# A change to a kernel

A Trainium2 kernel in raw Bass. Each change is traced through the code before it is run; then its result is given, and at the end why.

## The inputs

From the reference program:

~~~python
kernel_name = 'mk_recurrent_d1_jaxref_r8_b679c6'
~~~

The reference program's inputs, by name, type and shape:

~~~text
L0_attn_x: float32 [2, 2048, 128]
L0_attn_Wq: float32 [128, 1024]
L0_attn_Wk: float32 [128, 1024]
L0_attn_Wv: float32 [128, 1024]
L0_attn_Wb: float32 [128, 8]
L0_attn_Wa: float32 [128, 8]
L0_attn_Wo: float32 [1024, 128]
L0_attn_ln1_w: float32 [128]
L0_attn_ln1_b: float32 [128]
L0_attn_ln2_w: float32 [128]
L0_attn_ln2_b: float32 [128]
L0_attn_W1: float32 [128, 512]
L0_attn_b1: float32 [512]
L0_attn_W2: float32 [512, 128]
L0_attn_b2: float32 [128]
L0_ffn_gate_weight: float32 [32, 128]
L0_ffn_e_score_correction_bias: float32 [32]
L0_ffn_experts_gate_up: float32 [32, 128, 128]
L0_ffn_experts_down: float32 [32, 128, 64]
L0_ffn_shared_gate_w: float32 [128, 128]
L0_ffn_shared_up_w: float32 [128, 128]
L0_ffn_shared_down_w: float32 [128, 128]
~~~

## The kernel

This version passes the check below. Parts that the changes do not touch are left out, as marked.

~~~python
from contextlib import ExitStack
import numpy as np
import concourse.bass as bass
from concourse import mybir
ALU = mybir.AluOpType
ACT = mybir.ActivationFunctionType
F32 = mybir.dt.float32
BF16 = mybir.dt.bfloat16
I32 = mybir.dt.int32
AX_X = mybir.AxisListType.X
P = 128
HALF = 4
W4 = HALF * P
HP = P // 2
QP = P // 4
# ... lines 16 to 22 stand in the diff
MB = 4
LAGB = 3
# ... lines 25 to 27 left out
def nth(i, part=1, of=1):
    return of * i + part
def build(nc, x, wqkv, wba, wo, ln1, ln2, w1, b1, w2, b2, gate_t, ecb, wd, sh_gu, sh_down,
          c_ident, c_incl, c_after, c_level, c_eye, c_restart, c_slot, out):
    B, T, D = x.shape
    H = wo.shape[1]
    F = w1.shape[1]
    FB = F // P
    E = gate_t.shape[1]
    I = HP
    EG = E // NG
    HALVES = H // HALF
    STEPS = T // P
    TILES = B * STEPS
    GROUPS = TILES * HALVES
    CHUNKS = TILES // CHUNK
# ... lines 44 to 64 left out
    with ExitStack() as ctx:
        def sb(name, shape, dt=F32):
            return ctx.enter_context(nc.sbuf_tensor(name, shape, dt))
        def ps(name):
            return ctx.enter_context(nc.psum_tensor(name, [P, W4], F32))
        def dram(name, shape, dt=F32):
            return nc.dram_tensor(name, shape, dt, kind="Internal").ap()
# ... lines 72 to 84 left out
        ident = sb("ident", [P, P])
        incl = sb("incl", [P, P])
        after = sb("after", [P, P])
        level = sb("level", [P, P])
# ... lines 89 to 96 stand in the diff
        xn = sb("xn", [P, TILES, P])
        stat = sb("stat", [P, TILES, 6])
# ... lines 99 to 102 left out
        beta = sb("beta", [P, TILES, H])
        la = sb("la", [P, TILES, H])
        dec = sb("dec", [P, 3, TILES, H])
# ... lines 106 to 111 stand in the diff
        place = [0]
        def here(n):
            at = place[0]
            place[0] += n
            assert place[0] <= REGION, place[0]
            return region[:, at:at + n]
        n0 = here(2 * CHUNK * P).rearrange("p (a j d) -> p a j d", a=2, j=CHUNK)
        xnT = here(CHUNK * P).rearrange("p (j d) -> p j d", j=CHUNK)
        nTc = here(CHUNK * P).rearrange("p (j d) -> p j d", j=CHUNK)
        place[0] = KEEP
# ... lines 122 to 127 stand in the diff
        sfc = here(NT * E).rearrange("p (t e) -> p t e", t=NT)
        gmx = here(NT * NG).rearrange("p (t e) -> p t e", t=NT)
# ... lines 130 to 157 left out
        row = sb("row", [P, TILES, TOPK], I32)
# ... lines 159 to 183 left out
        qk = sb("qk", [P, 2, 2, W4])
        ssq = sb("ssq", [P, 2 * HALF])
        rn = sb("rn", [P, 3, 2 * HALF])
# ... lines 187 to 201 stand in the diff
        blkP = sb("blkP", [NQ, BASE, BASE])
        base = sb("base", [P, 2, HALVES, HALF, P])
        blocks_dram = dram("blocks_scratch", (NK, H, BASE, BASE))
        inverted_dram = dram("inverted_scratch", (NK, 2 * H, BASE * BASE))
        Wt = sb("Wt", [P, 2, W4])
        Tm = sb("Tm", [P, W4])
        Qm = sb("Qm", [P, W4])
        S = sb("S", [P, B, H, P])
        R = sb("R", [P, W4])
        U = sb("U", [P, W4])
        OT = sb("OT", [P, 2, W4])
# ... lines 213 to 224 left out
        psA = [ps("psA0"), ps("psA1")]
        psB = [ps("psB0"), ps("psB1")]
# ... lines 227 to 229 left out
        psLM = [psM, psL]
        Z0 = CHUNK * E
        def sem(name):
            return ctx.enter_context(nc.semaphore(name))
# ... lines 234 to 236 left out
        constants_ready = sem("constants_ready")
        passed = sem("passed")
        x_in = [sem(f"x_in{k}") for k in range(CHUNKS)]
# ... lines 240 to 286 left out
        kdec_ready = sem("kdec_ready")
# ... lines 288 to 307 stand in the diff
        W_done = sem("W_done")
        T_ready = sem("T_ready")
        W_ready = sem("W_ready")
# ... lines 311 to 365 left out
        def heads(t, n=HALF):
            return t.rearrange("p (h d) -> p h d", h=n)
        def along(t, n):
            return t.unsqueeze(len(t.shape)).to_broadcast([*t.shape, n])
        def across(t, n):
            return t.unsqueeze(1).to_broadcast([t.shape[0], n, t.shape[1]])
        def tile(s):
            return s // 2
# ... lines 374 to 382 left out
        def alive(s, total=GROUPS):
            return 0 <= s < total
# ... lines 385 to 393 left out
        def _(sp):
# ... lines 395 to 401 left out
                sp.dma_start(nT[:, t % 4, :], nT_dram[t]).then_inc(nT_in[t % 4], 16)
# ... lines 403 to 415 stand in the diff
                    sp.dma_start(blocks_dram[k].rearrange("h j i -> j h i"),
                                 MA[c, r:r + 2, :, 0, c].rearrange("j g h i -> j (g h) i")).then_inc(blocks_out, 16)
# ... lines 418 to 420 left out
            def inverses_in_place(t):
                sp.wait_ge(block_steps, nth(t, 2 * BASE, 2 * BASE))
                for a in range(2):
                    sp.dma_start(inverted_dram[:, a * H:(a + 1) * H, :],
# ... lines 425 to 431 stand in the diff
                                 inverted_dram[k].rearrange("n (j i) -> j n i", j=BASE)).then_inc(base_ready, 16)
# ... lines 433 to 490 left out
            for c in range(1, CHUNKS):
# ... lines 492 to 494 left out
            sp.dma_start(b2_sb[:], b2.partition_broadcast(P)).then_inc(weights, 16)
            sp.dma_start(ecb_sb[:], ecb.partition_broadcast(P)).then_inc(weights, 16)
            spill_nT(0)
# ... lines 498 to 504 stand in the diff
                t = tile(s - 2)
# ... lines 506 to 510 left out
                for f in finals_at(s - 2):
# ... lines 512 to 517 stand in the diff
                    if q is not None:
                        load_experts(q)
# ... lines 520 to 523 left out
                if s + 1 < CHUNKS:
                    spill_nT(s + 1)
                if s == min(3, CHUNKS):
                    sp.wait_ge(n0_turned, CHUNKS)
                    sp.wait_ge(logits_done, CHUNKS)
                    sp.wait_ge(nT_out, 16 * CHUNKS)
# ... lines 530 to 535 left out
                    load_rows(nb)
                if qa is not None:
# ... lines 538 to 543 stand in the diff
                    store_s(ft)
                for f in finals_at(s + 1):
# ... lines 546 to 553 left out
        def _(pe):
            def chunk_T(c):
# ... lines 556 to 559 left out
                for j in range(CHUNK):
                    last = nc.tensor.transpose(psB[j // HALF][:, (j % HALF) * P:(j % HALF + 1) * P], xn[:, c * CHUNK + j, :], ident[:])
                last.then_inc(xn_turned, 1)
                for j in range(CHUNK):
                    last = nc.tensor.transpose(psC[j // HALF][:, (j % HALF) * P:(j % HALF + 1) * P], n0[:, c % 2, j, :], ident[:])
                last.then_inc(n0_turned, 1)
# ... lines 566 to 572 stand in the diff
                last.then_inc(logits_done, 1)
                pe.wait_ge(nTc_ready, nth(c, 2, 2))
                for j in range(CHUNK):
                    last = nc.tensor.matmul(bank[:, Z0 + j * NZ:Z0 + (j + 1) * NZ], nTc[:, j, :], wba_sb[:], start=True, stop=True)
                last.then_inc(z_done, 1)
            def cum(c):
                pe.wait_ge(logalpha_ready, nth(c))
                bank = psLM[c % 2]
                n = CHUNK * H
                rhs = la[:, c * CHUNK:(c + 1) * CHUNK, :].rearrange("p t h -> p (t h)")
                nc.tensor.matmul(bank[:, Z0:Z0 + n], ones[:], rhs, start=True, stop=True)
                nc.tensor.matmul(bank[:, Z0 + 2 * n:Z0 + 3 * n], incl[:], rhs, start=True, stop=True)
# ... lines 585 to 591 stand in the diff
                nc.tensor.matmul(psM[:, 0:E], onesb[:], chosen[:, 17 + TILES - 1, :], start=False, stop=True).then_inc(counts_done, 1)
            def ranks(hh):
# ... lines 594 to 599 left out
                nc.tensor.matmul(psM[:, 0:NT * E], earlier[:], chosen[:, 17 + hh * NT:17 + (hh + 1) * NT, :].rearrange("p t e -> p (t e)"),
                                 start=False, stop=True).then_inc(ranks_done, 1)
            def begin():
                pe.wait_ge(early_weights, n_early)
                pe.wait_ge(constants_ready, 2)
# ... lines 605 to 608 left out
            def project(s, what, bank):
                half = s % 2
                return nc.tensor.matmul(psA[bank][:], nT[:, tile(s) % 4, :],
                                        wqkv_sb[:, what, half * W4:(half + 1) * W4], start=True, stop=True)
            def project_qk(s):
                pe.wait_ge(nT_in[tile(s) % 4], nth(tile(s) // 4, 16, 16))
                if alive(s - 1):
                    pe.wait_ge(MA_ready, nth(s - 1, 1, 2))
                project(s, 0, 0).then_inc(q_done, 1)
                if alive(s - 1):
                    pe.wait_ge(MA_ready, nth(s - 1, 2, 2))
# ... lines 620 to 623 left out
            def turn_hat(which, bank):
                for h in range(HALF):
                    last = nc.tensor.transpose(psA[bank][:, h * P:(h + 1) * P], hat[:, which, h * P:(h + 1) * P], ident[:])
                return last
            def turn_kq(s):
                pe.wait_ge(hats_ready, nth(s, 1, 2))
                pe.wait_ge(k_ready, nth(s))
                turn_hat(0, 1).then_inc(k_turned, 1)
# ... lines 632 to 649 stand in the diff
                    nc.tensor.matmul(psA[part][:, j * 2 * P:j * 2 * P + P], kT[:, r, c], kT[:, r, c], start=True, stop=True)
                    last = nc.tensor.matmul(psA[part][:, j * 2 * P + P:(j + 1) * 2 * P], kT[:, r, c], qT[:, c], start=True, stop=True)
                last.then_inc(products_done, 1)
            def first_P(s):
                pe.wait_ge(base_ready, nth(tile(s), 16 * NK, 16 * NK))
                if alive(s - 1):
                    pe.wait_ge(W_ready, nth(s - 1, NW, NW))
                for h in range(HALF):
                    last = nc.tensor.matmul(psB[0][:, h * P:(h + 1) * P], MA[:, s % 4, h, 0, :], base[:, 0, s % 2, h, :], start=True, stop=True)
                last.then_inc(P_done, 1)
            def first_T(s):
# ... lines 661 to 664 left out
                last.then_inc(T_done, 1)
            def second_P(s):
                pe.wait_ge(T_ready, nth(s, 1, 2))
# ... lines 668 to 673 left out
            def second_T(s):
                pe.wait_ge(Q_ready, nth(s, 2, NL))
                pe.wait_ge(W_ready, nth(s, 1, NW))
# ... lines 677 to 681 left out
                last.then_inc(T_done, 1)
            def last_P(s):
                pe.wait_ge(T_ready, nth(s, 2, 2))
                pe.sem_inc(passed, 1)
# ... lines 686 to 689 left out
            def last_W(s):
                pe.wait_ge(Q_ready, nth(s, NL, NL))
                pe.wait_ge(W_ready, nth(s, NW - 1, NW))
                pe.sem_inc(passed, 1)
# ... lines 694 to 708 left out
            def rec_U(s):
                pe.wait_ge(R_ready, nth(s))
                pe.wait_ge(W_ready, nth(s, NW, NW))
# ... lines 712 to 792 left out
            def fin_T(t):
                pe.wait_ge(h0_ready, nth(t))
                nc.tensor.transpose(psL[:, 384:512], h0[:], ident[:]).then_inc(h0_turned, 1)
# ... lines 796 to 808 left out
            for s in range(NSLOTS):
# ... lines 810 to 878 left out
                if qb is not None:
# ... lines 880 to 887 stand in the diff
                    last_W(bs)
# ... lines 889 to 897 left out
        def _(act):
            def use_exp_and_ln():
                act.preload_act_table_set("natural_log_exp_and_others")
# ... lines 901 to 909 left out
            def chunk_nT(c):
# ... lines 911 to 914 left out
                for k in range(2):
                    nc.scalar.activation(nTc[:, k * HALF:(k + 1) * HALF, :], heads(psC[k][:]), ACT.Identity,
                                         bias=ln1_sb[:, 1:2], scale=ln1_sb[:, 0:1]).then_inc(nTc_ready, 1)
# ... lines 918 to 926 left out
            def zero_rows(part, of):
                act.wait_ge(zeros_ready, 1)
                for i in range(part * ZEROS // of, (part + 1) * ZEROS // of):
                    act.dma_start(xs_dram[i * ZR:(i + 1) * ZR, :].rearrange("(p n) d -> p (n d)", p=P), zeros).then_inc(zeroed, 16)
            def gate_exps(c):
# ... lines 932 to 934 left out
                nc.scalar.activation(ez, zm, ACT.Exp, scale=-1.0).then_inc(expz_ready, 1)
                act.wait_ge(clamped, nth(c))
                sc = scores[:, c * CHUNK:(c + 1) * CHUNK, :]
# ... lines 938 to 943 stand in the diff
                bank = psLM[c % 2]
                n = CHUNK * H
                ts = slice(c * CHUNK, (c + 1) * CHUNK)
                nc.scalar.activation(dec[:, 0:2, ts, :], bank[:, Z0 + 2 * n:Z0 + 4 * n].rearrange("p (j t h) -> p j t h", j=2, t=CHUNK),
                                     ACT.Exp, scale=-1.0).then_inc(decays_ready, 1)
                nc.scalar.activation(dec[:, 2, ts, :], bank[:, Z0:Z0 + n].rearrange("p (t h) -> p t h", t=CHUNK), ACT.Exp, scale=-1.0).then_inc(decays_ready, 1)
# ... lines 950 to 955 stand in the diff
                if alive(s - 2):
                    act.wait_ge(hats_ready, nth(s - 2, 2, 2))
                nc.scalar.activation(qk[:, p, 0, :], psA[0][:], ACT.Silu).then_inc(q_ready, 1)
# ... lines 959 to 961 left out
                nc.scalar.activation(qk[:, p, 1, :], psA[1][:], ACT.Silu).then_inc(k_ready, 1)
# ... lines 963 to 968 left out
            def silu_v(s):
# ... lines 970 to 972 left out
                nc.scalar.activation(v[:, s % 4, :], psA[0][:], ACT.Silu).then_inc(v_ready, 1)
            def copy_kT(s):
                act.wait_ge(k_turned, nth(s))
# ... lines 976 to 988 stand in the diff
                               psB[0][0:HP, HALF * HP:W4].rearrange("p (h d) -> p h d", h=HALF)).then_inc(W_ready, 1)
# ... lines 990 to 994 left out
            def rec_OT(s):
# ... lines 996 to 998 left out
                nc.scalar.copy(OT[:, s % 2, :], psC[0][:]).then_inc(OT_ready, 1)
            def moe_xT(q):
                act.wait_ge(xs_turned, nth(q))
                nc.scalar.copy(xsT.rearrange("p j d -> p (j d)"), psM[:]).then_inc(xsT_ready, 1)
            def moe_silu(q):
                act.wait_ge(gu_done, nth(q))
                nc.scalar.activation(sgl, heads(psM[:])[:, :, 0:I], ACT.Silu).then_inc(sgl_ready, 1)
            def moe_y(q):
# ... lines 1007 to 1009 left out
                nc.scalar.copy(ey[:, q % 2].rearrange("p j d -> p (j d)"), psM[:]).then_inc(ey_ready, 1)
            def shared_xT(p):
                act.wait_ge(shx_turned, nth(p))
                nc.scalar.copy(shx[:].rearrange("p j d -> p (j d)"), psM[:, 0:2 * P]).then_inc(shx_ready, 1)
# ... lines 1014 to 1016 left out
            def shared_y(p):
# ... lines 1018 to 1020 left out
                nc.scalar.copy(shy[:].rearrange("p j d -> p (j d)"), psM[:, 0:2 * P]).then_inc(shy_ready, 1)
            def fin_gelu(t):
# ... lines 1023 to 1025 left out
                for k in range(FB):
                    nc.scalar.activation(gel[:, k, :], psL[:, k * P:(k + 1) * P], ACT.Gelu,
                                         bias=b1_sb[:, k:k + 1]).then_inc(gelu_ready, 1)
# ... lines 1029 to 1034 left out
            for s in range(NSLOTS):
# ... lines 1036 to 1067 left out
                    moe_xT(qb)
                if c:
# ... lines 1070 to 1081 stand in the diff
                    zero_rows(s, 2)
# ... lines 1083 to 1091 left out
        def _(dve):
            def begin():
                nc.vector.memset(ones[:], 1.0)
# ... lines 1095 to 1103 stand in the diff
                chunk_xn(0)
                nc.vector.memset(zeros, 0.0).then_inc(zeros_ready, 1)
                if CHUNKS > 1:
                    chunk_xn(1)
                chunk_xnT(0)
                chunk_clamp(0)
# ... lines 1110 to 1115 stand in the diff
                dve.wait_ge(x_in[c], 32)
                for j in range(CHUNK):
# ... lines 1118 to 1123 left out
            def chunk_xn(c):
                dve.wait_ge(rstd_ready, nth(c, 2, 6))
                for j in range(CHUNK):
                    t = c * CHUNK + j
                    nc.vector.tensor_scalar(xn[:, t, :], xn[:, t, :], mv[:, t, 0:1], r1[:, t:t + 1],
                                            ALU.subtract, ALU.mult).then_inc(xn_ready, 1)
            def chunk_xnT(c):
# ... lines 1131 to 1133 left out
                for k in range(2):
                    nc.vector.tensor_copy(xnT[:, k * HALF:(k + 1) * HALF, :], heads(psB[k][:])).then_inc(xnT_ready, 1)
            def chunk_clamp(c):
                bank = psLM[c % 2]
# ... lines 1138 to 1142 left out
                nc.vector.tensor_scalar(nz, zp[:, :, H:NZ], -1.0, 0.0, ALU.mult, ALU.max).then_inc(z_ready, 1)
                nc.vector.tensor_scalar(zm[:, :, 0:H], zp[:, :, 0:H], -80.0, None, ALU.max).then_inc(z_ready, 1)
                dve.wait_ge(z_ready, nth(c, 2, 3))
                nc.vector.scalar_tensor_tensor(zm[:, :, H:NZ], nz, 2.0, zp[:, :, H:NZ], ALU.mult, ALU.add).then_inc(z_ready, 1)
                nc.vector.tensor_scalar(scores[:, c * CHUNK:(c + 1) * CHUNK, :].rearrange("p t e -> p (t e)"), bank[:, 0:Z0],
                                        -80.0, None, ALU.max).then_inc(clamped, 1)
            def gates(c):
                dve.wait_ge(expz_ready, nth(c))
                nc.vector.tensor_scalar(ez, ez, 1.0, None, ALU.add).then_inc(sigmoid_ready, 1)
                dve.wait_ge(sigmoid_ready, nth(c, 1, 2))
                nc.vector.reciprocal(beta[:, c * CHUNK:(c + 1) * CHUNK, :], ez[:, :, 0:H]).then_inc(sigmoid_ready, 1)
            def gates_end(c):
# ... lines 1155 to 1160 stand in the diff
                    ins.then_inc(routed, 1)
                    done[0] += 1
                    dve.wait_ge(routed, done[0])
                def choose(val, thr, k, n, m, mask, dst):
# ... lines 1165 to 1170 left out
                    step(nc.vector.tensor_reduce(cnt, g, AX_X, ALU.add))
# ... lines 1172 to 1175 left out
                def groups_scored(hh):
# ... lines 1177 to 1179 left out
                    dve.wait_ge(exps_ready, (hh + 1) * CHUNKS // RH)
# ... lines 1181 to 1205 left out
                def running():
# ... lines 1207 to 1215 left out
                    dve.sem_inc(seen_ready, 1)
                def laid_out():
                    dve.wait_ge(counts_done, 1)
                    step(nc.vector.tensor_scalar(ni[:, 0:E], psM[:, 0:E], float(P - 1), None, ALU.add))
                    dve.sem_inc(counts_taken, 1)
# ... lines 1221 to 1228 left out
                def placed(hh):
# ... lines 1230 to 1233 left out
                    dve.sem_inc(ranks_taken, 1)
# ... lines 1235 to 1238 left out
                    if hh == RH - 1:
                        nc.vector.tensor_scalar(row[:], posk[:, :, 0:TOPK], 1.0, None, ALU.subtract).then_inc(rows_ready, 1)
                return groups_scored, groups_chosen, experts_chosen, running, laid_out, placed
            gt_groups = sb("gt_groups", [P, NT, NG])
            def shares(k):
                nc.vector.tensor_tensor(pick, posm, along(posk[:, :, k], E), ALU.is_equal).then_inc(shares_ready, 1)
                dve.wait_ge(shares_ready, nth(k, 1, 3))
                nc.vector.tensor_tensor(weighed, pick, scores, ALU.mult).then_inc(shares_ready, 1)
                dve.wait_ge(shares_ready, nth(k, 2, 3))
                nc.vector.tensor_reduce(share[:, k, :], weighed, AX_X, ALU.add).then_inc(shares_ready, 1)
            weighed = comb
            def block_rows(t, which):
                def step(ins, done):
                    ins.then_inc(block_steps, 1)
                    dve.wait_ge(block_steps, nth(t, done, 2 * BASE))
# ... lines 1254 to 1268 left out
            def sums(s):
# ... lines 1270 to 1272 left out
                nc.vector.tensor_reduce(ssq[:], qk2.rearrange("p a (h d) -> p (a h) d", h=HALF), AX_X, ALU.add).then_inc(sums_ready, 1)
            def hats(s):
                dve.wait_ge(norms_ready, nth(s, 2, 3))
                p = s % 2
                nc.vector.tensor_tensor(heads(hat[:, 0, :]), heads(qk[:, p, 1, :]), along(rn[:, 0, HALF:2 * HALF], P),
                                        ALU.mult).then_inc(hats_ready, 1)
                nc.vector.tensor_tensor(heads(hat[:, 1, :]), heads(qk[:, p, 0, :]), along(rn[:, 0, 0:HALF], P),
                                        ALU.mult).then_inc(hats_ready, 1)
            def copy_Tq(s):
# ... lines 1282 to 1285 left out
                nc.vector.tensor_copy(qT[:], psA[0][:]).then_inc(qT_ready, 1)
            def products(s):
                r = s % 4
                dve.wait_ge(decay_ready, nth(s))
                if alive(s - 4):
# ... lines 1291 to 1297 stand in the diff
                        d.unsqueeze(2).to_broadcast([P, 2, 2, P]), ALU.mult).then_inc(MA_ready, 1)
            def first_Q(s):
                dve.wait_ge(P_done, nth(s, 1, NL))
                if alive(s - 1):
                    dve.wait_ge(W_done, nth(s - 1))
# ... lines 1303 to 1312 stand in the diff
            def second_TW(s):
                dve.wait_ge(T_done, nth(s, 2, 2))
                nc.vector.tensor_copy(heads(Tm[QP:HP, :])[:, :, 0:QP], psB[1][QP:HP, 0:P].rearrange("p (h d) -> p h d", h=HALF)).then_inc(T_ready, 1)
                for at in (0, HP):
                    lo, hi = slice(at, at + QP), slice(at + QP, at + HP)
                    nc.vector.transpose(heads(Wt[lo, s % 2, :])[:, :, hi], psB[1][hi, 0:P].rearrange("p (h d) -> p h d", h=HALF)).then_inc(W_ready, 1)
            def last_Q(s):
                dve.wait_ge(P_done, nth(s, NL, NL))
                nc.vector.tensor_scalar(Qm[HP:P, 0:W4 // 2], psB[0][HP:P, 0:W4 // 2], -1.0, None,
                                        ALU.mult).then_inc(Q_ready, 1)
# ... lines 1323 to 1342 left out
            def moe_h(q):
                dve.wait_ge(sgl_ready, nth(q))
                nc.vector.tensor_tensor(eh, heads(psM[:])[:, :, I:2 * I], sgl, ALU.mult).then_inc(eh_ready, 1)
# ... lines 1346 to 1348 left out
            def shared_h(p):
                dve.wait_ge(shs_ready, nth(p))
                nc.vector.tensor_tensor(shh[:], psM[:].rearrange("p (j d) -> p j d", j=2)[:, :, P:2 * P], shh[:], ALU.mult).then_inc(shh_ready, 1)
# ... lines 1352 to 1354 left out
            def fin_norm(t):
# ... lines 1356 to 1358 left out
                nc.vector.tensor_tensor(x1[:], psL[:, 256:384], xn[:, t, :], ALU.add).then_inc(x1_ready, 1)
# ... lines 1360 to 1362 left out
                dve.sem_inc(passed, 1)
                nc.vector.bn_aggr(fmv[:], fstat[:]).then_inc(x1stats_ready, 1)
            def fin_h0(t):
                dve.wait_ge(x1rstd_ready, nth(t, 2, 2))
                nc.vector.tensor_scalar(h0[:], x1[:], fmv[:, 0:1], frstd[:, 1:2], ALU.subtract, ALU.mult).then_inc(h0_ready, 1)
            def fin_hT(t):
                dve.wait_ge(h0_turned, nth(t))
                nc.vector.tensor_scalar(hT2[:], psL[:, 384:512], ln2_sb[:, 0:1], ln2_sb[:, 1:2], ALU.mult, ALU.add).then_inc(hT_ready, 1)
            def fin_s(t):
# ... lines 1372 to 1375 left out
                nc.vector.tensor_tensor(fs[:, t % 2, :], psL[:, 256:384], x1b[:], ALU.add).then_inc(s_ready, 1)
            def fin_out(t):
# ... lines 1378 to 1380 left out
                nc.vector.tensor_tensor(fy, sres[:, t % 4, :], gsil[:, t % 2, :], ALU.mult).then_inc(y_ready, 1)
# ... lines 1382 to 1384 left out
                nc.vector.tensor_tensor(fo[:, t % 2, :], fy, xres[:, t % 4, :], ALU.add).then_inc(out_ready, 1)
            def mixing(t):
# ... lines 1387 to 1391 left out
                for k in range(TOPK):
                    nc.vector.scalar_tensor_tensor(m, gath[:, t % 4, k, :], share[:, k, t:t + 1],
                                                   m if k else gath[:, t % 4, TOPK, :], ALU.mult, ALU.add).then_inc(mixed, 1)
# ... lines 1395 to 1398 left out
            for s in range(NSLOTS):
# ... lines 1400 to 1409 left out
                ot = tile(s - LAGF - 1)
                o = s % 2 == 1 and alive(s - LAGF - 1)
                if 2 <= s < CHUNKS + 1:
                    gates_end(s - 1)
                if c:
                    rec_R(cs)
                if o:
                    fin_s(ot)
                if f:
                    fin_norm(ft)
                if 1 <= s < CHUNKS:
# ... lines 1421 to 1473 left out
                if blocks:
                    block_rows(bt, range(12, BASE - 1))
                if s + 2 < CHUNKS:
# ... lines 1477 to 1482 stand in the diff
                    groups_scored(0)
# ... lines 1484 to 1498 left out
        def _(pool):
            def begin():
                pool.wait_ge(constants_ready, 2)
# ... lines 1502 to 1504 left out
            def chunk_rsqrt(c):
# ... lines 1506 to 1510 left out
                nc.gpsimd.tensor_scalar(r0[:], var, EPS, None, ALU.add).then_inc(rstd_ready, 1)
# ... lines 1512 to 1514 left out
                nc.gpsimd.tensor_tensor(r0[:], var, r1[:, ts], ALU.mult).then_inc(rstd_ready, 1)
                pool.wait_ge(rstd_ready, nth(c, 3, 6))
                nc.gpsimd.tensor_tensor(r0[:], r0[:], r1[:, ts], ALU.mult).then_inc(rstd_ready, 1)
                pool.wait_ge(rstd_ready, nth(c, 4, 6))
                nc.gpsimd.tensor_scalar(r0[:], r0[:], EPS, None, ALU.add).then_inc(rstd_ready, 1)
                pool.wait_ge(rstd_ready, nth(c, 5, 6))
                nc.gpsimd.tensor_tensor(r2[:, ts], r0[:], nhalf[:], ALU.pow).then_inc(rstd_ready, 1)
            def scatter(i):
# ... lines 1523 to 1526 left out
                nc.gpsimd.indirect_dma_start(xs_dram, bass.IndirectOffsetOnAxis(row[:, t, k:k + 1], 0), xn[:, t, :], None).then_inc(scattered, 16)
            def gather(t):
# ... lines 1529 to 1534 left out
                for k in range(TOPK):
                    nc.gpsimd.indirect_dma_start(gath[:, t % 4, k, :], None, ys_dram, bass.IndirectOffsetOnAxis(row[:, t, k:k + 1], 0)).then_inc(gathered[t % 4], 16)
            def fin_rsqrt(t):
                pool.wait_ge(x1stats_ready, nth(t, 2, 2))
                pool.sem_inc(passed, 1)
                nc.gpsimd.tensor_scalar(frstd[:, 0:1], fmv[:, 1:2], EPS, None, ALU.add).then_inc(x1rstd_ready, 1)
                pool.wait_ge(x1rstd_ready, nth(t, 1, 2))
                nc.gpsimd.tensor_tensor(frstd[:, 1:2], frstd[:, 0:1], nhalf[:, 0:1], ALU.pow).then_inc(x1rstd_ready, 1)
            def norms(s):
                half = s % 2
                hs = slice(half * HALF, (half + 1) * HALF)
                pool.wait_ge(sums_ready, nth(s))
                if tile(s) % CHUNK == 0:
# ... lines 1548 to 1550 left out
                    if s % 2 == 0:
                        ts = slice(tile(s), tile(s) + CHUNK)
                        nc.gpsimd.tensor_tensor(dec[:, 1, ts, :], dec[:, 1, ts, :], beta[:, ts, :], ALU.mult).then_inc(beta_folded, 1)
# ... lines 1554 to 1556 left out
                pool.sem_inc(passed, 1)
                nc.gpsimd.tensor_scalar(rn[:, 1, :], ssq[:], L2EPS, None, ALU.add).then_inc(norms_ready, 1)
# ... lines 1559 to 1561 left out
                nc.gpsimd.tensor_tensor(rn[:, 2, HALF:2 * HALF], rn[:, 0, HALF:2 * HALF], dec_of(1, s), ALU.mult).then_inc(norms_ready, 1)
                pool.wait_ge(norms_ready, nth(s, 3, 3))
            def scale_qT(s):
                pool.wait_ge(qT_ready, nth(s))
# ... lines 1566 to 1568 left out
                nc.gpsimd.tensor_tensor(qgT[:, s % 4, :], qT[:], Eb[:, s % 2, :], ALU.mult).then_inc(qgT_ready, 1)
            def scale_k(s):
                if alive(s - 4):
# ... lines 1572 to 1596 stand in the diff
                    pool.wait_ge(s_ready, nth(t - 1))
                nc.gpsimd.tensor_tensor(x1b[:], x1[:], b2_sb[:], ALU.add).then_inc(x1b_ready, 1)
            begin()
            for s in range(NSLOTS):
# ... lines 1601 to 1606 left out
                if f:
# ... lines 1608 to 1614 stand in the diff
                    gather(t)
                for i in mine[0:most]:
# ... lines 1617 to 1627 stand in the diff
                    scatter(i)
def kernel(**inputs):
    import concourse.bacc as bacc
    from concourse.bass_utils import run_bass_kernel_spmd
    a = {k.replace("L0_attn_", "a_").replace("L0_ffn_", "f_"): np.asarray(v) for k, v in inputs.items()}
    D = a["a_x"].shape[-1]
    H = a["a_Wb"].shape[1]
    F = a["a_W1"].shape[1]
    E, two_i, _ = a["f_experts_gate_up"].shape
    I = two_i // 2
# ... lines 1638 to 1644 stand in the diff
    wd[1, :, I:2 * I, P:] = a["f_experts_down"].transpose(0, 2, 1)
    nt = min(RT, tiles)
    restart = np.concatenate([np.arange(nt * E) % E != 0, np.arange(nt * NG) % NG != 0]).astype(np.float32)
    arrays = dict(
        x=a["a_x"],
        wqkv=put(np.stack([a["a_Wq"], a["a_Wk"], a["a_Wv"]], 1)),
        wba=put(np.concatenate([a["a_Wb"], a["a_Wa"]], 1)),
        wo=put(a["a_Wo"].reshape(H, P, D).transpose(1, 0, 2)),
        ln1=put(np.stack([a["a_ln1_w"], a["a_ln1_b"]], 1)),
        ln2=put(np.stack([a["a_ln2_w"], a["a_ln2_b"]], 1)),
# ... lines 1655 to 1678 left out
~~~

## The check

Each version is built for the chip and then run in the instruction-level simulator with its race detector on. The run must end, and the outputs must be finite and agree with the reference within bounds. A version can fail by a data race, a semaphore race, a deadlock, NaN or inf, wrong values, a read of memory that it has not written, or a refusal by the build. The simulator fills memory that was never written with NaN and refuses most reads of bytes that still belong to an earlier tile.

## Change 1, to the kernel above

~~~diff
--- before.py
+++ after.py
@@ -16,7 +16,7 @@
 EPS = 1e-5
 L2EPS = 1e-6
 BASE = 16
-BIG = 30000.0
+BIG = 1e9
 NG, KG, TOPK, SCALE = 8, 4, 6, 2.5
 CHUNK = 8
 RT = 16
@@ -89,8 +89,6 @@
         eye = sb("eye", [NQ, BASE, BASE])
         ones = sb("ones", [P, P])
         nhalf = sb("nhalf", [P, 2 * HALF])
-        identb = sb("identb", [P, P], BF16)
-        below = sb("below", [P, P], BF16)
         onesb = sb("onesb", [P, P], BF16)
         earlier = sb("earlier", [P, P], BF16)
         slot_ids = sb("slot_ids", [P, 2])
@@ -106,6 +104,7 @@
         nT = sb("nT", [P, 4, P])
         nT_dram = dram("nT_scratch", (TILES, P, P))
         E_dram = dram("E_scratch", (TILES, H * P))
+        C_dram = dram("C_scratch", (TILES, H * P))
         REGION = 7424
         KEEP = 4736
         region = sb("region", [P, REGION])
@@ -122,6 +121,7 @@
         zm = here(CHUNK * NZ).rearrange("p (t z) -> p t z", t=CHUNK)
         ez = here(CHUNK * NZ).rearrange("p (t z) -> p t z", t=CHUNK)
         nz = here(CHUNK * H).rearrange("p (t z) -> p t z", t=CHUNK)
+        lb = here(CHUNK * H).rearrange("p (t z) -> p t z", t=CHUNK)
         keep = place[0]
         scores = here(TILES * E).rearrange("p (t e) -> p t e", t=TILES)
         place[0] = 0
@@ -187,15 +187,14 @@
         hat = sb("hat", [P, 2, W4])
         Eb = sb("Eb", [P, 2, W4])
         erow = sb("erow", [CHUNK * H, P])
+        crow = sb("crow", [CHUNK * H, P])
         qk2 = hat[:, 0:2, :]
         v = sb("v", [P, 4, W4])
         kdec = sb("kdec", [P, 4, W4])
         kT = sb("kT", [P, 4, W4])
         qT = sb("qT", [P, W4])
         qgT = sb("qgT", [P, 4, W4])
-        rhsD = sb("rhsD", [P, W4])
-        expD = sb("expD", [P, W4])
-        decay = sb("decay", [P, W4])
+        decay = sb("decay", [P, 2, W4])
         MA = sb("MA", [P, 4, HALF, 2, P])
         blkM = sb("blkM", [NQ, BASE, BASE])
         blkT = sb("blkT", [NQ, 2, BASE, BASE])
@@ -288,20 +287,22 @@
         cumT_done = sem("cumT_done")
         erow_ready = sem("erow_ready")
         erow_out = sem("erow_out")
+        bias_ready = sem("bias_ready")
+        logb_ready = sem("logb_ready")
+        crow_out = sem("crow_out")
+        crow_ready = sem("crow_ready")
         E_in = [sem(f"E_in{k}") for k in range(2)]
+        C_in = [sem(f"C_in{k}") for k in range(2)]
         beta_folded = sem("beta_folded")
         k_turned = sem("k_turned")
         q_turned = sem("q_turned")
         kT_ready = sem("kT_ready")
         qT_ready = sem("qT_ready")
         qgT_ready = sem("qgT_ready")
-        rhsD_ready = sem("rhsD_ready")
-        D_done = sem("D_done")
-        expD_ready = sem("expD_ready")
+        masked = sem("masked")
         decay_ready = sem("decay_ready")
         products_done = sem("products_done")
         MA_ready = sem("MA_ready")
-        diagonal_set = sem("diagonal_set")
         P_done = sem("P_done")
         Q_ready = sem("Q_ready")
         T_done = sem("T_done")
@@ -403,13 +404,21 @@
             def spill_E(c):
                 sp.wait_ge(erow_ready, nth(c))
                 sp.dma_start(E_dram[c * CHUNK:(c + 1) * CHUNK, :].rearrange("t (h i) -> (t h) i", h=H), erow[:]).then_inc(erow_out, 16)
+            def spill_C(c):
+                sp.wait_ge(crow_ready, nth(c))
+                sp.dma_start(C_dram[c * CHUNK:(c + 1) * CHUNK, :].rearrange("t (h i) -> (t h) i", h=H), crow[:]).then_inc(crow_out, 16)
+            def load_C(s):
+                sp.wait_ge(crow_out, nth(tile(s) // CHUNK, 16, 16))
+                if alive(s - 2):
+                    sp.wait_ge(MA_ready, nth(s - 2, 2, 2))
+                sp.dma_start(decay[:, s % 2, :], C_dram[tile(s), (s % 2) * W4:(s % 2 + 1) * W4].partition_broadcast(P)).then_inc(C_in[s % 2], 16)
             def load_E(s):
                 sp.wait_ge(erow_out, nth(tile(s) // CHUNK, 16, 16))
                 if alive(s - 2):
                     sp.wait_ge(qgT_ready, nth(s - 2))
                 sp.dma_start(Eb[:, s % 2, :], E_dram[tile(s), (s % 2) * W4:(s % 2 + 1) * W4].partition_broadcast(P)).then_inc(E_in[s % 2], 16)
             def blocks_to_partitions(t):
-                sp.wait_ge(diagonal_set, nth(2 * t + 1))
+                sp.wait_ge(MA_ready, nth(2 * t + 1, 2, 2))
                 r = (2 * t) % 4
                 for k in range(NK):
                     c = slice(k * BASE, (k + 1) * BASE)
@@ -425,7 +434,7 @@
                                  blkT[:, a].rearrange("q j i -> q (j i)")).then_inc(inverted_out, 16)
                 sp.wait_ge(inverted_out, nth(t, 32, 32))
                 if alive(t - 1):
-                    sp.wait_ge(T_done, nth(2 * (t - 1) + 1, 1, 2))
+                    sp.wait_ge(T_ready, nth(2 * (t - 1) + 1, 1, 2))
                 for k in range(NK):
                     c = slice(k * BASE, (k + 1) * BASE)
                     sp.dma_start(base[c, :, :, :, c].rearrange("j a g h i -> j (a g h) i"),
@@ -498,7 +507,9 @@
             for t in range(min(4, TILES)):
                 load_nT(t)
             spill_E(0)
+            spill_C(0)
             for k in range(2):
+                load_C(k)
                 load_E(k)
             for s in range(NSLOTS):
                 even = s % 2 == 0
@@ -512,6 +523,8 @@
                     store(f)
                 if blocks:
                     blocks_to_partitions(t)
+                if s >= 1 and alive(s + 1):
+                    load_C(s + 1)
                 if pb is not None:
                     store_batch(pb)
                 for q in (na, nb):
@@ -538,6 +551,7 @@
                     store_batch(qa)
                 if 2 <= s < CHUNKS + 1:
                     spill_E(s - 1)
+                    spill_C(s - 1)
                 if alive(s + 2):
                     load_E(s + 2)
                 if not even and alive(ft, TILES) and s >= LAGF:
@@ -566,7 +580,8 @@
             def chunk_z(c):
                 pe.wait_ge(xnT_ready, nth(c, 2, 2))
                 if c >= 2:
-                    pe.wait_ge(erow_ready, nth(c - 2))
+                    pe.wait_ge(crow_ready, nth(c - 2))
+                    pe.wait_ge(bias_ready, nth(c - 2))
                 bank = psLM[c % 2]
                 for j in range(CHUNK):
                     last = nc.tensor.matmul(bank[:, j * E:(j + 1) * E], xnT[:, j, :], gate_sb[:], start=True, stop=True)
@@ -585,7 +600,8 @@
                 nc.tensor.matmul(bank[:, Z0 + 3 * n:Z0 + 4 * n], after[:], rhs, start=True, stop=True).then_inc(cum_done, 1)
                 nc.tensor.matmul(bank[0:n, 0:P], rhs, incl[:], start=True, stop=True).then_inc(cumT_done, 1)
             def counts():
-                pe.wait_ge(erow_ready, CHUNKS)
+                pe.wait_ge(crow_ready, CHUNKS)
+                pe.wait_ge(bias_ready, CHUNKS)
                 pe.wait_ge(seen_ready, 1)
                 pe.wait_ge(clamped, RH)
                 nc.tensor.matmul(psM[:, 0:E], onesb[:], seenA[:, 16 + TILES - 1, :], start=True, stop=False)
@@ -632,18 +648,10 @@
                 pe.wait_ge(hats_ready, nth(s, 2, 2))
                 pe.wait_ge(v_ready, nth(s))
                 turn_hat(1, 0).then_inc(q_turned, 1)
-            def decays(s):
-                pe.wait_ge(rhsD_ready, nth(s))
-                pe.wait_ge(qT_ready, nth(s))
-                nc.tensor.matmul(psA[0][:], after[:], rhsD[:], start=True, stop=False)
-                for h in range(HALF):
-                    last = nc.tensor.matmul(psA[0][:, h * P:(h + 1) * P], identb[:], below[:], start=False,
-                                            stop=h == HALF - 1)
-                last.then_inc(D_done, 1)
             def products(s, part):
                 if part == 0:
                     pe.wait_ge(kT_ready, nth(s))
-                    pe.wait_ge(expD_ready, nth(s))
+                    pe.wait_ge(qT_ready, nth(s))
                 r = s % 4
                 for j in range(2):
                     c = slice((2 * part + j) * P, (2 * part + j + 1) * P)
@@ -880,8 +888,6 @@
                     moe_hT(qb)
                 if s == SCAT0 - 1:
                     ranks(0)
-                if a:
-                    decays(s)
                 if sp_ is not None:
                     shared_Y(sp_)
                 if b:
@@ -938,6 +944,9 @@
                 nc.scalar.activation(sc, sc, ACT.Exp, scale=-1.0).then_inc(exps_ready, 1)
                 act.wait_ge(sigmoid_ready, nth(c, 1, 2))
                 nc.scalar.activation(la[:, c * CHUNK:(c + 1) * CHUNK, :], ez[:, :, H:NZ], ACT.Ln).then_inc(logz_ready, 1)
+                if c:
+                    act.wait_ge(bias_ready, nth(c - 1))
+                nc.scalar.activation(lb, ez[:, :, 0:H], ACT.Ln).then_inc(logb_ready, 1)
             def decay_exps(c):
                 act.wait_ge(cum_done, nth(c))
                 act.wait_ge(cumT_done, nth(c))
@@ -950,6 +959,9 @@
                 if c:
                     act.wait_ge(erow_out, nth(c - 1, 16, 16))
                 nc.scalar.activation(erow[:], bank[0:n, 0:P], ACT.Exp, scale=-1.0).then_inc(erow_ready, 1)
+                if c:
+                    act.wait_ge(crow_out, nth(c - 1, 16, 16))
+                nc.scalar.copy(crow[:], bank[0:n, 0:P]).then_inc(crow_ready, 1)
             def silu_qk(s):
                 p = s % 2
                 act.wait_ge(q_done, nth(s))
@@ -976,13 +988,16 @@
                 if alive(s - 4):
                     act.wait_ge(KS_done, nth(s - 4))
                 nc.scalar.copy(kT[:, s % 4, :], psA[1][:]).then_inc(kT_ready, 1)
-            def exp_D(s):
-                if s % 2 == 0:
-                    use_exp_and_ln()
-                act.wait_ge(D_done, nth(s))
-                if alive(s - 1):
-                    act.wait_ge(decay_ready, nth(s - 1))
-                nc.scalar.activation(expD[:], psA[0][:], ACT.Exp, scale=-1.0).then_inc(expD_ready, 1)
+            def exp_D(t):
+                use_exp_and_ln()
+                if t % CHUNK == 0:
+                    act.wait_ge(bias_ready, nth(t // CHUNK))
+                for half in range(2):
+                    act.wait_ge(masked, nth(2 * t + half))
+                    for h in range(HALF):
+                        row = decay[:, half, h * P:(h + 1) * P]
+                        last = nc.scalar.activation(row, row, ACT.Exp, bias=la[:, t, half * HALF + h:half * HALF + h + 1], scale=-1.0)
+                    last.then_inc(decay_ready, 1)
             def last_W(s):
                 act.wait_ge(W_done, nth(s))
                 nc.scalar.copy(heads(Wt[0:HP, s % 2, :])[:, :, HP:P],
@@ -1070,12 +1085,12 @@
                     rec_OT(cs)
                 if qb is not None:
                     moe_silu(qb)
-                if a:
-                    exp_D(s)
+                if a and s % 2 == 0:
+                    exp_D(tile(s))
+                if 2 <= s < CHUNKS + 1:
+                    decay_exps(s - 1)
                 if 1 <= s < CHUNKS:
                     gate_exps(s)
-                if 2 <= s < CHUNKS + 1:
-                    decay_exps(s - 1)
                 if s + 2 < CHUNKS:
                     chunk_n0(s + 2)
                 if s < 2:
@@ -1095,9 +1110,7 @@
                 nc.vector.memset(nhalf[:], -0.5)
                 nc.vector.memset(onesb[:], 1.0)
                 dve.wait_ge(early_weights, n_early)
-                nc.vector.tensor_copy(identb[:], ident[:])
-                nc.vector.tensor_tensor(earlier[:], incl[:], ident[:], ALU.subtract)
-                nc.vector.tensor_scalar(below[:], incl[:], -BIG, BIG, ALU.mult, ALU.add).then_inc(constants_ready, 2)
+                nc.vector.tensor_tensor(earlier[:], incl[:], ident[:], ALU.subtract).then_inc(constants_ready, 2)
                 chunk_stats(0)
                 if CHUNKS > 1:
                     chunk_stats(1)
@@ -1110,6 +1123,7 @@
                 nc.vector.memset(base[:].rearrange("p a g h i -> p (a g h i)"), 0.0)
                 gates(0)
                 gates_end(0)
+                decay_bias(0)
                 nc.vector.memset(chosen[:, 0:17, :].rearrange("p t e -> p (t e)"), 0.0)
                 nc.vector.memset(seenA[:, 0:16, :].rearrange("p t e -> p (t e)"), 0.0)
             def chunk_stats(c):
@@ -1155,6 +1169,13 @@
                 dve.wait_ge(logz_ready, nth(c))
                 ts = slice(c * CHUNK, (c + 1) * CHUNK)
                 nc.vector.tensor_tensor(la[:, ts, :], la[:, ts, :], nz, ALU.add).then_inc(logalpha_ready, 1)
+            def decay_bias(c):
+                dve.wait_ge(crow_ready, nth(c))
+                dve.wait_ge(logb_ready, nth(c))
+                n = CHUNK * H
+                nc.vector.tensor_tensor(la[:, c * CHUNK:(c + 1) * CHUNK, :],
+                                        psLM[c % 2][:, Z0 + 2 * n:Z0 + 3 * n].rearrange("p (t h) -> p t h", t=CHUNK),
+                                        lb, ALU.subtract).then_inc(bias_ready, 1)
             def router():
                 done = [0]
                 def step(ins):
@@ -1291,7 +1312,7 @@
                     dve.wait_ge(OT_done, nth(s - 4))
                 for part in range(2):
                     dve.wait_ge(products_done, nth(s, part + 1, 2))
-                    d = decay[:, part * 2 * P:(part + 1) * 2 * P].rearrange("p (h i) -> p h i", h=2)
+                    d = decay[:, s % 2, part * 2 * P:(part + 1) * 2 * P].rearrange("p (h i) -> p h i", h=2)
                     nc.vector.tensor_tensor(
                         MA[:, r, 2 * part:2 * part + 2, :, :],
                         psA[part][:].rearrange("p (h a i) -> p h a i", h=2, a=2),
@@ -1303,10 +1324,11 @@
                 nc.vector.tensor_tensor(heads(Qm[:]), heads(psB[0][:]), across(level[:], HALF), ALU.mult).then_inc(Q_ready, 1)
             def first_TW(s):
                 dve.wait_ge(T_done, nth(s, 1, 2))
-                nc.vector.tensor_copy(Tm[:], psB[1][:]).then_inc(T_ready, 1)
+                nc.vector.tensor_tensor(Tm[:], psB[1][:], base[:, 0, s % 2].rearrange("p h d -> p (h d)"), ALU.add).then_inc(T_ready, 1)
                 if alive(s - 2):
                     dve.wait_ge(U_done, nth(s - 2))
-                nc.vector.transpose(Wt[:, s % 2, :], psB[1][:]).then_inc(W_ready, 1)
+                dve.wait_ge(T_ready, nth(s, 1, 2))
+                nc.vector.transpose(Wt[:, s % 2, :], Tm[:]).then_inc(W_ready, 1)
             def second_Q(s):
                 dve.wait_ge(P_done, nth(s, 2, NL))
                 nc.vector.tensor_scalar(Qm[:, 0:P], psB[0][:, 0:P], -1.0, None, ALU.mult).then_inc(Q_ready, 1)
@@ -1477,6 +1499,8 @@
                     chunk_xn(s + 2)
                 if a:
                     products(s)
+                if 2 <= s < CHUNKS + 1:
+                    decay_bias(s - 1)
                 if 1 <= s < CHUNKS:
                     gates(s)
                 if s == 3:
@@ -1572,25 +1596,11 @@
                     pool.wait_ge(dS_done, nth(s - 4))
                 nc.gpsimd.tensor_tensor(heads(kdec[:, s % 4, :]), heads(qk[:, s % 2, 1, :]),
                                         along(rn[:, 2, HALF:2 * HALF], P), ALU.mult).then_inc(kdec_ready, 1)
-            def rhs_D(s):
-                half = s % 2
-                if alive(s - 1):
-                    pool.wait_ge(D_done, nth(s - 1))
-                nc.gpsimd.tensor_tensor(heads(rhsD[:]), across(incl[:], HALF),
-                                        along(la[:, tile(s), half * HALF:(half + 1) * HALF], P), ALU.mult).then_inc(rhsD_ready, 1)
-            def beta_decay(s):
-                half = s % 2
-                pool.wait_ge(expD_ready, nth(s))
-                if alive(s - 1):
-                    pool.wait_ge(MA_ready, nth(s - 1, 2, 2))
-                nc.gpsimd.tensor_tensor(heads(decay[:]), heads(expD[:]),
-                                        along(beta[:, tile(s), half * HALF:(half + 1) * HALF], P), ALU.mult).then_inc(decay_ready, 1)
-            def diagonal(s):
-                m = MA[:, s % 4, :, 0, :]
-                pool.wait_ge(MA_ready, nth(s, 2, 2))
-                pool.sem_inc(passed, 1)
-                nc.gpsimd.affine_select(out=m, in_=m, compare_op=ALU.not_equal, fill=1.0, base=0,
-                                        pattern=[[0, HALF], [-1, P]], channel_multiplier=1).then_inc(diagonal_set, 1)
+            def causal(s):
+                d = heads(decay[:, s % 2, :])
+                pool.wait_ge(C_in[s % 2], nth(s // 2, 16, 16))
+                nc.gpsimd.affine_select(out=d, in_=d, compare_op=ALU.is_ge, fill=BIG, base=0,
+                                        pattern=[[0, HALF], [1, P]], channel_multiplier=-1).then_inc(masked, 1)
             def fin_bias(t):
                 pool.wait_ge(x1_ready, nth(t))
                 if t:
@@ -1608,7 +1618,6 @@
                     fin_rsqrt(ft)
                 if a:
                     norms(s)
-                    rhs_D(s)
                 if f:
                     fin_bias(ft)
                 for t in coming[0:1]:
@@ -1617,11 +1626,12 @@
                     scatter(i)
                 if s + 2 < CHUNKS:
                     chunk_rsqrt(s + 2)
+                if a and s % 2 == 0:
+                    causal(s)
+                    causal(s + 1)
                 if a:
                     scale_qT(s)
                     scale_k(s)
-                    beta_decay(s)
-                    diagonal(s)
                 for t in coming[1:2]:
                     gather(t)
                 for i in mine[most:]:
@@ -1638,7 +1648,7 @@
     tiles = a["a_x"].shape[0] * a["a_x"].shape[1] // P
     put = np.ascontiguousarray
     i, j = np.arange(P)[:, None], np.arange(P)[None, :]
-    level = ((i == j) * 1.0 - ((i // (2 * BASE) == j // (2 * BASE)) & (i // BASE > j // BASE))).astype(np.float32)
+    level = (-1.0 * ((i // (2 * BASE) == j // (2 * BASE)) & (i // BASE > j // BASE))).astype(np.float32)
     wd = np.zeros((2, E, P, 2 * P), np.float32)
     wd[:, :, :, 0:P] = a["f_experts_gate_up"].transpose(0, 2, 1)
     wd[0, :, 0:I, P:] = a["f_experts_down"].transpose(0, 2, 1)
~~~

### Trace

1. The diff, in order.
- `BIG` 30000 to 1e9. `identb` and `below` go; `C_dram`, `lb` (64 columns of `region`) and `crow` come. `rhsD` and `expD` go; `decay` becomes `[P, 2, W4]`.
- Semaphores `bias_ready`, `logb_ready`, `crow_out`, `crow_ready`, `C_in[2]`, `masked` come; `rhsD_ready`, `D_done`, `expD_ready`, `diagonal_set` go.
- SP: `spill_C`, `load_C`; `blocks_to_partitions` waits on `MA_ready`, `inverses_in_place` on `T_ready`.
- PE: `chunk_z` and `counts` wait on `crow_ready` and `bias_ready`; `decays` goes; `products` waits on `qT_ready`.
- ACT: Ln into `lb`, copy into `crow`, `exp_D` per tile, `decay_exps` before `gate_exps`.
- DVE: `decay_bias`; `first_TW` adds `base` and transposes `Tm`; `constants_ready` moves.
- Pool: `causal` replaces `rhs_D`, `beta_decay`, `diagonal`. Host: `level` loses its identity.

2. Is the decay algebra kept? Old: the sum of `la` over j<k<=i, exponentiated negatively, times beta_j. New: C_i is broadcast from `crow`; the bias is C_j minus ln(1+exp(-z_b)), which is C_j + ln beta_j. `exp(-C_i + bias)` is the same quantity. `affine_select` keeps -p+i >= 0, the triangle of `incl`, and fills 1e9, whose exponential is 0. The algebra agrees.

3. Does dropping the unit diagonal break the inverse? The first level needs only P entries with i//16 > j//16, which take off-block A times the block inverse X. Old T = X(I - A_off X); new T = X(-A_off X) + X, with X = `base[:, 0]`. These are equal. The block recurrence's body is largely left out; its printed range ends at `BASE - 1`, and whether it reads the diagonal is not shown.

4. Is `Tm` safe for the transpose? `dve.wait_ge(T_ready, nth(s, 1, 2))` stands between the write and the read. The Trainium skill says the Vector engine's pipeline drain does not make a same-engine read-after-write safe, and here the semaphore does. `base` is rewritten only after `T_ready` 2(2t-1)+1, which is the new last reader's increment. Closed.

5. Is `la` overwritten too early by `decay_bias`? `crow_ready` comes after `cumT_done` and `cum_done`, so PE has read `la`. The PSUM read at `Z0+2n` comes after ACT's last read of that bank for the chunk, since the crow copy is the last ACT read. `chunk_z(c)` waits for `bias_ready` of c-2 before rewriting the bank. Ordered.

6. Could `lb` or `ez` be lost? `lb` is rewritten after `bias_ready` of c-1; `ez` is read between the add (`sigmoid_ready` 2c+1) and ACT's own next write. `lb` raises `keep` by 64 columns; `region`'s later layout is left out.

7. Does the new order block? Slot 1: ACT issues the exp for `ez`, waits for sigmoid, then `bias_ready` >= 1, met in DVE's `begin`. Slot 2: `exp_D(1)` comes before `decay_exps(1)`; SP issues `load_C(3)` after `MA_ready` 4 from slot 1, ahead of `spill_C(1)`. DVE places `decay_bias(1)` before `gates(2)`. At tile 8, slot 16, `bias_ready` >= 2 was met in slot 2. No cycle shows in the printed lines.

8. Are the loads into `decay` ordered with their users? `load_C(s)` waits `MA_ready` nth(s-2,2,2), so the last reader of slot s%2 has finished. Pool waits `C_in[s % 2]` at nth(s//2,16,16): group 0 waits 16, group 2 waits 32, group 3 waits 32 on the other semaphore. The full sixteen is what the Trainium skill requires for landed data. `crow_out` stays serial because ACT rewrites `crow` only after the previous spill has completed.

9. Is ACT ordered behind Pool's `causal`? Pool: `causal(s)` ends in `.then_inc(masked, 1)`, one increment per group, so `masked` is s+1 once group s is masked. ACT: `act.wait_ge(masked, 2 * t + half)`.
- Group 0 (t=0, half=0): the wait is for 0, true at the start; 1 is needed.
- Group 1: the wait is for 1, met by `causal(0)`; 2 is needed.
- Group 2 (t=1): the wait is for 2, already met in slot 0 by `causal(1)`; 3 is needed.
- Last group G-1: the wait is for G-1; G is needed.
`nth(i)` returns i+1, and every neighbouring wait applies it; this one does not.

10. Does any other wait close group 0? `bias_ready` >= 1 comes from `crow_ready` and `logb_ready`; it says nothing of the spill to `C_dram`, the broadcast load into `decay[:, 0]`, or Pool's select. ACT's silu and `copy_kT` waits rest on PE and norms; Pool's `norms(0)` precedes `causal(0)` in Pool's program. None of these is behind `causal(0)` or `C_in`. So ACT's in-place exp on `decay[:, 0, :]` is unordered against both the DMA write and Pool's in-place write.

11. Group 2 likewise: `load_C(2)` is issued in slot 1 and `causal(2)` in slot 2, while ACT's wait for 2 holds already. ACT's slot 2 work may meet the select on `decay[:, 0, :]`. The fault repeats every tile.

12. Remaining places. In `exp_D` only the fourth head increments `decay_ready`; the Trainium skill gives ScalarE's queue as strict FIFO, and `begin` on DVE uses the same form. `products` writes `psA[0]` after `qT_ready` and `psA[1]` after `kT_ready`, so both banks are free. The local `row` in `exp_D` shadows the scatter tensor only inside that function.

13. Weighing: the missing one in the `masked` wait leaves ACT's read and write unordered with Pool and the DMA on every tile. That holds in the dependency structure whatever the timing. Unwritten NaN bytes or wrong exponentials are possible consequences, depending on who arrives first. The forecast is that the race detector reports two unordered accesses to `decay`.

Verdict before the run: it fails with a data race (chance of passing: 4 in 100).

### Result

The version passed the check. It also gave the right result on a Trainium2 chip.

## Why change 1 passed

A near version produced NaN or inf:

~~~text
NonfiniteError: dt.float32@decay_set:[[1024, 128], [1, 128]]_acted has 1216 nonfinite elements, 7.421875%
~~~

From that version to this one (the hunks that bear on the fault; 3 others are left out):

~~~diff
--- before.py
+++ after.py
@@ -17,4 +17,5 @@
 L2EPS = 1e-6
 BASE = 16
+BIG = 1e9
 NG, KG, TOPK, SCALE = 8, 4, 6, 2.5
 CHUNK = 8
@@ -299,5 +300,5 @@
         qT_ready = sem("qT_ready")
         qgT_ready = sem("qgT_ready")
-        expD_ready = sem("expD_ready")
+        masked = sem("masked")
         decay_ready = sem("decay_ready")
         products_done = sem("products_done")
@@ -993,9 +994,9 @@
                     act.wait_ge(bias_ready, nth(t // CHUNK))
                 for half in range(2):
-                    act.wait_ge(C_in[half], nth(t, 16, 16))
+                    act.wait_ge(masked, nth(2 * t + half))
                     for h in range(HALF):
                         row = decay[:, half, h * P:(h + 1) * P]
                         last = nc.scalar.activation(row, row, ACT.Exp, bias=la[:, t, half * HALF + h:half * HALF + h + 1], scale=-1.0)
-                    last.then_inc(expD_ready, 1)
+                    last.then_inc(decay_ready, 1)
             def last_W(s):
                 act.wait_ge(W_done, nth(s))
@@ -1597,7 +1599,7 @@
             def causal(s):
                 d = heads(decay[:, s % 2, :])
-                pool.wait_ge(expD_ready, nth(s))
-                nc.gpsimd.affine_select(out=d, in_=d, compare_op=ALU.is_ge, fill=0.0, base=0,
-                                        pattern=[[0, HALF], [1, P]], channel_multiplier=-1).then_inc(decay_ready, 1)
+                pool.wait_ge(C_in[s % 2], nth(s // 2, 16, 16))
+                nc.gpsimd.affine_select(out=d, in_=d, compare_op=ALU.is_ge, fill=BIG, base=0,
+                                        pattern=[[0, HALF], [1, P]], channel_multiplier=-1).then_inc(masked, 1)
             def fin_bias(t):
                 pool.wait_ge(x1_ready, nth(t))
@@ -1625,8 +1627,10 @@
                 if s + 2 < CHUNKS:
                     chunk_rsqrt(s + 2)
+                if a and s % 2 == 0:
+                    causal(s)
+                    causal(s + 1)
                 if a:
                     scale_qT(s)
                     scale_k(s)
-                    causal(s)
                 for t in coming[1:2]:
                     gather(t)
~~~

The easiest place to break is the strict lower triangle of `decay`, where the partition j exceeds the column i. There `-C_i + bias` holds C_j minus C_i plus ln beta_j with j > i, and C is a running sum of negated log alphas, so the exponent can be large and positive and its exponential can exceed the fp32 range. `causal` runs first, with `fill=BIG`, and `exp_D` follows behind `act.wait_ge(masked, nth(2 * t + half))`: the exponential sees about -1e9 and returns 0. `nth(i)` is i+1, so group 0 waits for 1 and group 2 for 3, each being that group's own select. The select in turn waits for the full 16 per load on `C_in[s % 2]`.

The near version ran `ACT.Exp` on the raw broadcast behind `C_in[half]` and only afterwards selected with `fill=0.0`. Its message names `decay_set` with rows of 128 by 128 and the suffix `_acted`, which points to the activation's output: 1216 of 16384 is 7.421875%. Those elements are likely the corner of one head with high partitions and low columns, though the message does not list them. A later fill would overwrite them, but the check counts inf on the way. The deciding rule is the check's "finite", stated by the message; the sign of the exponent comes from the code.

The trace in hindsight. Step 9 is false. It writes `act.wait_ge(masked, 2 * t + half)`, while the printed line is `act.wait_ge(masked, nth(2 * t + half))`. The values it recites, 0, 1, 2 and G-1, should be 1, 2, 3 and G, exactly the counts after `causal` of the same group. Rereading the added line in the `exp_D` hunk would have shown it. Steps 10, 11 and 13 build on the misquotation and fall with it; ACT is ordered behind Pool, and Pool behind the load. The passing version has no such race.

Step 2 checked that the filled value exponentiates to 0 but never asked what the exponential would give in the masked half without the fill, which is the real risk here. The orderings in steps 4, 5 and 7 stand as counted.

To carry over. Copy a wait from the printed line with its wrapper before counting it. Where a causal mask and an exponential of differences of cumulative sums are split into steps, check that the mask comes first and that its fill drives the exponential to 0.
